# Two modulated transformer layers, the second with top-two routed experts

A Trainium2 kernel in raw Bass, and a series of changes to it. Each change is traced through the code, then its result is given.

SP, Pool, ACT, DVE and PE each run a loop over `B` = 4 batches, and each batch has `NPH` = 8 phases. `phase_end` closes a phase: an engine adds one to `s_phase` and waits for `b * (5 * NPH) + 5 * (ph + 1)`, so 40 increments make a batch. SP loads `x` and `mod` at the top of a batch, moves head data through `parts_d` and `mrow_d`, and stores `x` to `base_d` and `t2` to `flat_d` at the end. To close the last phase SP only increments `s_phase`, and it does the matching wait at the top of the next batch or after the loop. After the loop the SBUF from `arena` upward is reused by the `later` tensors, and token rows are scattered to expert slots, multiplied and combined.

## The inputs

The reference program's inputs, by name, type and shape:

~~~text
L0_attn_x: float32 [4, 1024, 256]
L0_attn_wq: float32 [256, 256]
L0_attn_wk: float32 [256, 256]
L0_attn_wv: float32 [256, 256]
L0_ffn_w_gate: float32 [704, 256]
L0_ffn_w_up: float32 [704, 256]
L0_ffn_w_down: float32 [256, 704]
L0_c: float32 [4, 256]
L0_wmod: float32 [256, 1536]
L1_attn_W_attn: float32 [512, 256]
L1_attn_alpha: float32 []
L1_attn_beta: float32 []
L1_attn_gamma: float32 []
L1_ffn_ln1_g: float32 [256]
L1_ffn_ln1_b: float32 [256]
L1_ffn_ln2_g: float32 [256]
L1_ffn_ln2_b: float32 [256]
L1_ffn_Wq: float32 [256, 256]
L1_ffn_bq: float32 [256]
L1_ffn_Wk: float32 [256, 256]
L1_ffn_bk: float32 [256]
L1_ffn_Wv: float32 [256, 256]
L1_ffn_bv: float32 [256]
L1_ffn_Wp: float32 [256, 256]
L1_ffn_bp: float32 [256]
L1_ffn_gate_W: float32 [256, 8]
L1_ffn_gate_b: float32 [8]
L1_ffn_exp_W1: float32 [8, 256, 1024]
L1_ffn_exp_b1: float32 [8, 1024]
L1_ffn_exp_W2: float32 [8, 1024, 256]
L1_ffn_exp_b2: float32 [8, 256]
L1_c: float32 [4, 256]
L1_wmod: float32 [256, 1536]
~~~

## The kernel

This version passes the check below. Parts that the changes do not touch are left out, as marked.

~~~python
from contextlib import ExitStack
import concourse.bass as bass
from concourse import mybir
F32 = mybir.dt.float32
BF16 = mybir.dt.bfloat16
I32 = mybir.dt.int32
U32 = mybir.dt.uint32
ALU = mybir.AluOpType
ACT = mybir.ActivationFunctionType
AX = mybir.AxisListType
P = 128
B, T, D = 4, 1024, 256
TT = T // P
KC = D // P
BANK = 512
INNER = 704
IC = -(-INNER // P)
IW = [min(P, INNER - P * c) for c in range(IC)]
WP = 88
WG = INNER // WP
FPB = 16
MODS = 6
SA, CA, GA, SB, CB, GB = range(MODS)
NHEAD, HD = 16, 16
HG = 4
GROUPS = NHEAD // HG
NE, HID = 8, 1024
EPS = 1e-5
NEG = -1.0e30
SHRINK = 1.0 - 2.0 ** -24
SCALE0 = D ** -0.5
SCALE1 = HD ** -0.5
V_BANKS = (0, 2)
A_BANKS = (4, 5)
O_BANKS = (6, 7)
Q_PART = (0, 0, 1, 1, 0, 2)
K_PART = (0, 1, 0, 1, 2, 0)
NPART = 3
STACK = HD * len(Q_PART)
UNITS = HG * TT
CHUNKS = T // BANK
STEPS = [(qc, kt) for qc in range(CHUNKS) for kt in range((qc + 1) * BANK // P)]
PIECES = HG * len(STEPS)
ER = 8
YB, TB = 6, 7
TILES = (2 * B * T // P + NE - 1 + 1) // 2 * 2
SLOTS = TILES * P
HC = HID // P
CB_SLOTS = 4
NTT = B * TT
class Side:
    def __init__(self, eng, full, free, banks, per_batch, batch):
        self.eng, self.full, self.free, self.banks = eng, full, free, banks
        self.per_batch, self.batch, self.n = per_batch, batch, 0
    def bank(self):
        return self.banks[self.n % len(self.banks)]
    def wait_free(self):
        if self.n >= len(self.banks):
            self.eng.wait_ge(self.free, self.batch * self.per_batch + (self.n + 1 - len(self.banks)))
    def wait_full(self):
        self.eng.wait_ge(self.full, self.batch * self.per_batch + (self.n + 1))
    def next(self, k=1):
        self.n += k
        assert self.n <= self.per_batch
def build(nc, A, out):
    ctx = ExitStack()
    with ctx:
        def sb(name, shape, dt=F32):
            return ctx.enter_context(nc.sbuf_tensor(name, shape, dt))
        def sem(name):
            return ctx.enter_context(nc.semaphore(name))
        ident = sb("ident", [P, P])
        ones = sb("ones", [P, P])
        upto = sb("upto", [P, P])
        top_v = sb("top_v", [P, NTT, 2])
        top_i = sb("top_i", [P, NTT, 2])
        arena = nc.sbuf_base
        w0 = sb("w0_qkv", [P, 3, KC, D])
        wgu = sb("w0_gate_up", [P, 2, KC, INNER])
        wdn = sb("w0_down", [P, IC, D])
        wa = sb("w1_attn", [P, KC, 2 * D])
        w1 = sb("w1_qkvp", [P, 4, KC, D])
        gate_w = sb("gate_w", [P, KC, NE])
        rows = sb("rows", [P, 6, D])
        gate_b = sb("gate_b", [P, NE])
        bqk = sb("bqk", [P, 2, KC])
        abg = sb("abg", [P, 3])
        identb = sb("identb", [P, P], BF16)
        mask_q = sb("mask_q", [P, P], BF16)
        mask_k = sb("mask_k", [P, P], BF16)
        cnt = sb("cnt", [P, TT])
        mhalf = sb("mhalf", [P, TT])
        eps = sb("eps", [P, TT])
        zero = sb("zero", [P, D])
        downto = sb("downto", [P, P])
        cT = sb("cT", [P, 2, KC, B])
        cs = sb("cs", [P, 2, KC, B])
        mod = sb("mod", [P, 2, MODS, D])
        x = sb("x", [P, TT, D])
        h = sb("h", [P, TT, D])
        hT = sb("hT", [P, KC, T])
        t1 = sb("t1", [P, TT * D])
        t2 = sb("t2", [P, TT * D])
        t3 = sb("t3", [P, TT * D])
        qT = sb("qT", [P, KC, T])
        kT = sb("kT", [P, KC, T])
        v = sb("v", [P, TT, D])
        E = sb("E", [P, 2, T])
        ET = sb("ET", [P, 2, TT, P])
        st = sb("st", [P, TT, 6])
        mv = sb("mv", [P, TT, 2])
        rstd = sb("rstd", [P, TT])
        am = sb("am", [P, P])
        sc = sb("sc", [P, P])
        rs = sb("rs", [P, P])
        nb = sb("nb", [P, TT])
        mneg = sb("mneg", [P, TT])
        rsum = sb("rsum", [P, TT])
        rinv = sb("rinv", [P, TT])
        tx = sb("tx", [P, 2, D])
        qs = [z[:].rearrange(r).bitcast(BF16).rearrange("p (g t) -> p g t", g=HG)
              for z, r in ((qT, "p c t -> p (c t)"), (E, "p c t -> p (c t)"))]
        ks = [z[:].rearrange(r).bitcast(BF16).rearrange("p (g t) -> p g t", g=HG)
              for z, r in ((kT, "p c t -> p (c t)"), (ET, "p a b c -> p (a b c)"))]
        er = sb("er", [P, ER, BANK])
        vg = sb("vg", [P, 2, TT, HG, 32])
        y = sb("y", [P, TT, D])
        yT = sb("yT", [P, BANK])
        parts = sb("parts", [P, 2, NPART, BANK], BF16)
        qf = sb("qf", [P, 2, BANK])
        mcol = sb("mcol", [P, UNITS])
        mres = sb("mres", [UNITS, P])
        mrow = sb("mrow", [UNITS, NPART, P], BF16)
        rinv4 = sb("rinv4", [P, 4, HG])
        cg = sb("cg", [P, TT])
        lg = sb("lg", [P, TT, NE])
        m8 = sb("m8", [P, TT, NE])
        i8 = sb("i8", [P, TT, NE], U32)
        qT_flat = qT[:].rearrange("p c t -> p (c t)")
        kT_flat = kT[:].rearrange("p c t -> p (c t)")
        place = [arena]
        def later(name, shape, dt=F32, at=None):
            size = 2 if dt == BF16 else 4
            for n in shape[1:]:
                size *= n
            where = place[0] if at is None else at
            if at is None:
                place[0] += (size + 31) // 32 * 32
            return nc.alloc_sbuf_tensor_at(name, shape, dt, offset=where)
        W1s = later("W1s", [P, NE, KC, HID])
        W2s = later("W2s", [P, NE, HC, D])
        b1s = later("b1s", [NPART, NE, HID], BF16)
        b2s = later("b2s", [NPART, NE, D], BF16)
        ones3 = later("ones3", [NPART, P], BF16)
        xg = later("xg", [P, 2, D])
        xgT = later("xgT", [P, 2, D])
        mid_at = place[0]
        mid = later("mid", [P, 2, HID])
        midT = later("midT", [P, 2, HID])
        fl = later("fl", [P, 2, TT, D], at=mid_at)
        cmb = later("cmb", [P, 3, CB_SLOTS, D], at=mid_at)
        yo = later("yo", [P, 2, D])
        gb4 = later("gb4", [P, B, D])
        strict = later("strict", [P, P])
        iota_e = later("iota_e", [P, NE])
        iota_t = later("iota_t", [P, TILES])
        iota_n = later("iota_n", [P, NTT])
        hot1 = later("hot1", [P, NTT, NE])
        hot2 = later("hot2", [P, NTT, NE])
        hot = later("hot", [P, NTT, NE])
        tot = later("tot", [P, NTT, NE])
        scan_a = later("scan_a", [P, NTT, NE])
        scan_b = later("scan_b", [P, NTT, NE])
        cmp_n = later("cmp_n", [P, NE, NTT])
        cmp_t = later("cmp_t", [P, TILES, NE])
        ntile = later("ntile", [P, NE])
        cum_a = later("cum_a", [P, NE])
        cum_b = later("cum_b", [P, NE])
        first = later("first", [P, NE])
        te_f = later("te_f", [P, TILES])
        te_i = later("te_i", [P, TILES], I32)
        slot_f = later("slot_f", [P, 2, NTT])
        slot_i = later("slot_i", [P, 2, NTT], I32)
        wdiff = later("wdiff", [P, NTT])
        wt = later("wt", [P, 2, NTT])
        assert place[0] <= nc.sbuf_usable_end
        ps = ctx.enter_context(nc.psum_tensor("ps", [P, 8, BANK], F32))
        def bank2(n):
            return ps[:, n:n + 2].rearrange("p a n -> p (a n)")
        def wmod_piece(i):
            buf = (t2[:], t3[:], h[:].rearrange("p t d -> p (t d)"))[i // 2]
            return buf[:, (i % 2) * KC * BANK:(i % 2 + 1) * KC * BANK].rearrange("p (c n) -> p c n", c=KC)
        MP = MODS * D // BANK
        def raw_weight(buf, m):
            if m < 2:
                return buf[0:WP, 0:WG * D].rearrange("p (g n) -> p g n", n=D)
            return buf[:, 0:KC * INNER].rearrange("p (g n) -> p g n", n=INNER)
        BR = NE * (HC + KC)
        braw = er[0:BR, 0, 0:P]
        bres = er[0:BR, 1, 0:P]
        bpart = parts[0:BR, 0, :, 0:P]
        bias_d = nc.dram_tensor("bias_d", [NPART, BR, P], BF16).ap()
        mod_d = nc.dram_tensor("mod_d", [B, 2 * MODS * D], F32).ap()
        parts_d = nc.dram_tensor("parts_d", [2, NPART, D, T], BF16).ap()
        mrow_d = nc.dram_tensor("mrow_d", [NPART, UNITS, P], BF16).ap()
        base_d = nc.dram_tensor("base_d", [B, T, D], F32).ap()
        flat_d = nc.dram_tensor("flat_d", [B, T, D], F32).ap()
        xs_d = nc.dram_tensor("xs_d", [SLOTS, D], F32).ap()
        ys_d = nc.dram_tensor("ys_d", [SLOTS, D], F32).ap()
        s_w = sem("weights_in")
        s_const = sem("constants_made")
        s_wld = sem("ffn_weight_in")
        s_wq = sem("ffn_weight_quantised")
        s_wt = sem("ffn_weight_turned")
        s_wc = sem("ffn_weight_copied")
        s_cs = sem("silu_c_made")
        s_modp = sem("mod_summed")
        s_modw = sem("mod_rows_made")
        s_mods = sem("mod_stored")
        s_phase = sem("phase_ended")
        s_x = sem("batch_in")
        s_out = sem("batch_out")
        s_mv = sem("moments_made")
        s_rstd = sem("rstd_made")
        s_h = sem("tokens_made")
        v_full, v_free = sem("v_slot_full"), sem("v_slot_free")
        a_full, a_free = sem("a_slot_full"), sem("a_slot_free")
        o_full, o_free = sem("o_slot_full"), sem("o_slot_free")
        s_scores = sem("scores_ready")
        s_bias = sem("exp_bias_ready")
        s_exp = sem("exp_done")
        s_masked = sem("exp_masked")
        s_silu = sem("silu_done")
        s_hid = sem("hidden_made")
        s_split = sem("q_k_rounded")
        s_parts = sem("parts_made")
        s_pout = [sem("parts0_stored"), sem("parts1_stored")]
        s_stack = [sem("stack0_in"), sem("stack1_in")]
        s_vg = sem("group_values_made")
        s_one = sem("stack_ones_made")
        t_full, t_free = sem("turned_full"), sem("turned_free")
        s_mrow = sem("maximum_parts_made")
        s_mst = sem("maximum_stored")
        s_min = sem("maximum_in")
        s_av = sem("piece_used")
        s_yT = sem("products_copied")
        s_prefix = sem("prefix_made")
        s_maxed = sem("maxima_made")
        s_vf = sem("values_made")
        s_yh = sem("heads_done")
        s_store = sem("rows_made")
        s_braw = sem("expert_bias_in")
        s_bsplit = sem("expert_bias_split")
        s_bst = sem("expert_bias_stored")
        s_zeros = sem("rows_zeroed")
        s_wexp = sem("expert_weights_in")
        s_mconst = sem("expert_constants_made")
        s_hot = sem("hot_made")
        s_counts = sem("counts_made")
        s_route = sem("route_made")
        s_wdiff = sem("logits_subtracted")
        s_wexpd = sem("logits_exponent")
        s_fl = [sem("flat0_in"), sem("flat1_in")]
        s_sent = [sem("rows0_sent"), sem("rows1_sent")]
        s_xg = [sem("x0_in"), sem("x1_in")]
        s_tx, s_xTc = sem("x_turned"), sem("x_copied")
        s_mid, s_gelu = sem("mid_summed"), sem("gelu_done")
        s_tm, s_midT = sem("mid_turned"), sem("mid_copied")
        s_y2, s_yo = sem("expert_out_summed"), sem("expert_out_copied")
        s_ys = [sem("y0_stored"), sem("y1_stored")]
        s_got = [sem(f"rows_got{k}") for k in range(CB_SLOTS)]
        s_rest = [sem(f"rest_in{k}") for k in range(CB_SLOTS)]
        s_cmb = sem("rows_combined")
        s_fin = [sem(f"result_stored{k}") for k in range(CB_SLOTS)]
        s_bout = sem("rows_stored")
        W_TOTAL = 16 * (9 + 6 + 1 + 2 + 3 + 2 + 2 * MP)
        NPH = 8
        PIECES_A = 2 * GROUPS * PIECES
        V_PB = 2 + 2 * TT + 2 + 2 * GROUPS * UNITS
        A_L0 = 4 + 8 + sum(-(-(j + 1) // 4) for j in range(TT)) + 4 + 2 * TT
        A_PB = A_L0 + 4 + 8 + 4 + 8 + 4 + 4 + PIECES_A
        O_PB = 2 * TT + TT + TT + 1
        H_PB = 6
        LN_PB = 6
        T_PH = 3 * GROUPS
        block = ctx.enter_context(nc.Block())
        def phase_end(eng, b, ph):
            if eng is nc.sync:
                eng.sem_inc(s_phase, 1)
            else:
                eng.drain().then_inc(s_phase, 1)
            eng.wait_ge(s_phase, b * (5 * NPH) + 5 * (ph + 1))
        @block.sync
        def _(sp):
            def result_out(t):
                sp.wait_ge(s_cmb, t + 1)
                sp.dma_start(out[t // TT, t % TT * P:(t % TT + 1) * P], cmb[:, 2, t % CB_SLOTS])\
                  .then_inc(s_fin[t % CB_SLOTS], 16)
            for name, dst in (("wq", w0[:, 0]), ("wk", w0[:, 1]), ("wv", w0[:, 2]), ("wa", wa[:]),
                              ("Wq", w1[:, 0]), ("Wk", w1[:, 1]), ("Wv", w1[:, 2]), ("Wp", w1[:, 3]),
                              ("gate_W", gate_w[:])):
                sp.dma_start(dst, A[name].rearrange("(c p) n -> p c n", p=P)).then_inc(s_w, 16)
            for i, name in enumerate(("ln1_g", "ln1_b", "ln2_g", "ln2_b", "bv", "bp")):
                sp.dma_start(rows[:, i, :], A[name].partition_broadcast(P)).then_inc(s_w, 16)
            sp.dma_start(gate_b[:], A["gate_b"].partition_broadcast(P)).then_inc(s_w, 16)
            for i, name in enumerate(("bq", "bk")):
                sp.dma_start(bqk[:, i, :], A[name].rearrange("(c p) -> p c", p=P),
                             allow_slow_non_contiguous=True).then_inc(s_w, 16)
            for i, name in enumerate(("alpha", "beta", "gamma")):
                sp.dma_start(abg[:, i:i + 1], A[name].partition_broadcast(P)).then_inc(s_w, 16)
            for L in range(2):
                sp.dma_start(cT[:, L], A[f"cT{L}"].rearrange("(c p) b -> p c b", p=P)).then_inc(s_w, 16)
                for i in range(MP):
                    sp.dma_start(wmod_piece(L * MP + i), A[f"wmod{L}"].rearrange("(c p) n -> p c n", p=P)[
                        :, :, i * BANK:(i + 1) * BANK]).then_inc(s_w, 16)
            sp.dma_start(er[0:NE * HC, 0, 0:P], A["b1"].rearrange("e (c p) -> (e c) p", p=P)).then_inc(s_braw, 16)
            sp.dma_start(er[NE * HC:BR, 0, 0:P], A["b2"].rearrange("e (c p) -> (e c) p", p=P)).then_inc(s_braw, 16)
            for m, name in enumerate(("w_gate", "w_up", "w_down")):
                if m:
                    sp.wait_ge(s_wq, m)
                sp.dma_start(raw_weight(t1, m), A[name].rearrange("(g p) n -> p g n", p=WP if m < 2 else P))\
                  .then_inc(s_wld, 16)
            sp.wait_ge(s_modw, 1)
            sp.dma_start(mod_d, mod[0:B].rearrange("b l m d -> b (l m d)")).then_inc(s_mods, 16)
            sp.wait_ge(s_bsplit, 1)
            sp.dma_start(bias_d.rearrange("n r p -> r n p"), bpart).then_inc(s_bst, 16)
            sp.wait_ge(s_bst, 16)
            sp.wait_ge(s_mods, 16)
            sp.wait_ge(s_wc, 3)
            sp.wait_ge(s_const, 1)
            sp.dma_start(xs_d.rearrange("(t p) d -> p t d", p=P),
                         zero[:].unsqueeze(1).broadcast_to([P, TILES, D])).then_inc(s_zeros, 16)
            with sp.Fori(0, B) as b:
                sp.wait_ge(s_phase, b * (5 * NPH))
                sp.dma_start(x[:], A["x"][bass.ds(b, 1)].rearrange("o (t p) d -> p (o t) d", p=P)).then_inc(s_x, 16)
                sp.dma_start(mod[:].rearrange("p l m d -> p (l m d)"),
                             mod_d[bass.ds(b, 1)].rearrange("o m -> (o m)").partition_broadcast(P)).then_inc(s_x, 16)
                for ph in range(4):
                    phase_end(sp, b, ph)
                def heads(i):
                    for n in range(8):
                        k, m, half = n // 4, n // 2 % 2, n % 2
                        sp.wait_ge(s_parts, i * 8 + (n + 1))
                        sp.dma_start(parts_d[k].rearrange("n (m p) t -> m p n t", p=P)[
                            m, :, :, half * BANK:(half + 1) * BANK], parts[:, n % 2]).then_inc(s_pout[n % 2], 16)
                    for p in s_pout:
                        sp.wait_ge(p, i * 64 + 64)
                    for g in range(GROUPS):
                        if g >= 2:
                            sp.wait_ge(s_av, i * (GROUPS * PIECES) + (g - 1) * PIECES)
                        for k, rows_of, dst in ((0, Q_PART, qs), (1, K_PART, ks)):
                            for r, part in enumerate(rows_of):
                                sp.dma_start(dst[g % 2][r * HD:(r + 1) * HD],
                                             parts_d[k, part, g * HG * HD:(g + 1) * HG * HD].rearrange(
                                                 "(g d) t -> d g t", d=HD)).then_inc(s_stack[g % 2], 16)
                        if g >= 1:
                            maxima(i, g - 1)
                    maxima(i, GROUPS - 1)
                def maxima(i, g):
                    sp.wait_ge(s_mrow, i * GROUPS + (g + 1))
                    sp.dma_start(mrow_d.rearrange("n u q -> u n q"), mrow[:]).then_inc(s_mst, 16)
                    sp.wait_ge(s_mst, i * (16 * GROUPS) + 16 * (g + 1))
                    sp.dma_start(qs[g % 2][STACK:STACK + NPART],
                                 mrow_d.rearrange("n (g t) q -> n g (t q)", g=HG)).then_inc(s_min, 16)
                heads(b * 2)
                phase_end(sp, b, 4)
                phase_end(sp, b, 5)
                heads(b * 2 + 1)
                phase_end(sp, b, 6)
                sp.wait_ge(s_store, b * 2 + 1)
                sp.dma_start(base_d[bass.ds(b, 1)].rearrange("o (t p) d -> p (o t) d", p=P), x[:]).then_inc(s_bout, 16)
                sp.wait_ge(s_store, b * 2 + 2)
                sp.dma_start(flat_d[bass.ds(b, 1)].rearrange("o (t p) d -> p (o t) d", p=P),
                             t2[:].rearrange("p (t d) -> p t d", d=D)).then_inc(s_bout, 16)
                sp.wait_ge(s_bout, (b + 1) * 32)
                sp.sem_inc(s_phase, 1)
            sp.wait_ge(s_phase, B * (5 * NPH))
            for c in range(B):
                if c >= 2:
                    sp.wait_ge(s_sent[c % 2], 32 * TT * (c // 2))
                sp.dma_start(fl[:, c % 2], flat_d[c].rearrange("(t p) d -> p t d", p=P)).then_inc(s_fl[c % 2], 16)
                if c == 1:
                    sp.dma_start(b1s[:].rearrange("n e h -> n (e h)"),
                                 bias_d.rearrange("n r p -> n (r p)")[:, 0:NE * HID]).then_inc(s_wexp, 16)
                    sp.dma_start(b2s[:].rearrange("n e h -> n (e h)"),
                                 bias_d.rearrange("n r p -> n (r p)")[:, NE * HID:]).then_inc(s_wexp, 16)
                    sp.dma_start(gb4[:], mod_d[:, (MODS + GB) * D:(MODS + GB + 1) * D].partition_broadcast(P))\
                      .then_inc(s_wexp, 16)
                    for e in range(NE):
                        sp.dma_start(W1s[:, e], A["W1"][e].rearrange("(c p) n -> p c n", p=P)).then_inc(s_wexp, 16)
                        sp.dma_start(W2s[:, e], A["W2"][e].rearrange("(c p) n -> p c n", p=P)).then_inc(s_wexp, 16)
            for p in s_sent:
                sp.wait_ge(p, 32 * TT * (B // 2))
            def x_in(j, half, k):
                sp.dma_start(xg[:, k], xs_d[bass.ds(j * P, P)] if not isinstance(j, int) else xs_d[j * P:(j + 1) * P])\
                  .then_inc(s_xg[k], 16)
            def y_out(j, half, k):
                sp.wait_ge(s_yo, j + 1)
                sp.dma_start(ys_d[bass.ds(j * P, P)] if not isinstance(j, int) else ys_d[j * P:(j + 1) * P], yo[:, k])\
                  .then_inc(s_ys[k], 16)
            def sp_pair(half, last=False):
                for k in range(2):
                    j = half * 2 + k
                    if not last:
                        sp.wait_ge(s_tx, j + 1)
                        x_in(j + 2, half + 1, k)
                    y_out(j, half, k)
            x_in(0, 0, 0)
            x_in(1, 0, 1)
            with sp.Fori(0, TILES // 2 - 1) as half:
                sp_pair(half)
            sp_pair(TILES // 2 - 1, last=True)
            for t in range(NTT):
                k, r = t % CB_SLOTS, t // CB_SLOTS
                if r:
                    sp.wait_ge(s_fin[k], 16 * r)
                else:
                    for q in range(2):
                        sp.wait_ge(s_ys[q], 16 * (TILES // 2))
                sp.dma_start(cmb[:, 2, k], base_d[t // TT, t % TT * P:(t % TT + 1) * P]).then_inc(s_rest[k], 16)
                if t >= 2:
                    result_out(t - 2)
            result_out(NTT - 2)
            result_out(NTT - 1)
            for k in range(CB_SLOTS):
                sp.wait_ge(s_fin[k], 16 * (NTT // CB_SLOTS))
        @block.gpsimd
        def _(pool):
            pool.memset(ident[:], 0.0)
            pool.memset(identb[:], 0.0)
            pool.memset(ones[:], 1.0)
            pool.memset(upto[:], 1.0)
            pool.memset(mask_q[:], 0.0)
            pool.memset(mask_k[:], 0.0)
            pool.memset(mhalf[:], -0.5)
            pool.memset(eps[:], EPS)
            pool.memset(zero[:], 0.0)
            pool.memset(downto[:], 1.0)
            pool.memset(vg[:], 0.0)
            pool.iota(cnt[:], [[P, TT]], base=1, channel_multiplier=1, allow_small_or_imprecise_dtypes=True)
            pool.drain()
            for m in (ident, identb):
                pool.affine_select(out=m[:], in_=m[:], compare_op=ALU.not_equal, fill=1.0, base=0,
                                   pattern=[[-1, P]], channel_multiplier=1)
            pool.affine_select(out=upto[:], in_=upto[:], compare_op=ALU.is_ge, fill=0.0, base=0,
                               pattern=[[1, P]], channel_multiplier=-1)
            pool.affine_select(out=downto[:], in_=downto[:], compare_op=ALU.is_ge, fill=0.0, base=0,
                               pattern=[[-1, P]], channel_multiplier=1)
            for g in range(2):
                pool.memset(vg[:, g, :, :, HD:HD + 1], 1.0)
            pool.affine_select(out=mask_q[:], in_=mask_q[:], compare_op=ALU.is_ge, fill=NEG, base=0,
                               pattern=[[-1, P]], channel_multiplier=1)
            pool.affine_select(out=mask_k[:], in_=mask_k[:], compare_op=ALU.is_ge, fill=NEG, base=0,
                               pattern=[[1, P]], channel_multiplier=-1)
            pool.drain().then_inc(s_const, 1)
            def roots(b, n):
                pool.wait_ge(s_mv, b * LN_PB + (n + 1))
                pool.tensor_tensor(rstd[:], mv[:, :, 1], eps[:], ALU.add)
                pool.drain()
                pool.tensor_tensor(rstd[:], rstd[:], mhalf[:], ALU.pow)
                pool.drain().then_inc(s_rstd, 1)
            with pool.Fori(0, B) as b:
                roots(b, 0)
                phase_end(pool, b, 0)
                for j in range(TT):
                    pool.wait_ge(s_exp, b * TT + (j + 1))
                    blk = E[:, j % 2, j * P:(j + 1) * P]
                    pool.tensor_tensor(blk, blk, downto[:], ALU.mult).then_inc(s_masked, 1)
                phase_end(pool, b, 1)
                roots(b, 1)
                phase_end(pool, b, 2)
                roots(b, 2)
                phase_end(pool, b, 3)
                def heads(i, values):
                    for g in range(GROUPS):
                        if g >= 2:
                            pool.wait_ge(s_av, i * (GROUPS * PIECES) + (g - 1) * PIECES)
                        w = HG * HD
                        for t in range(TT):
                            pool.tensor_tensor(vg[:, g % 2, t, :, 0:HD],
                                               values[:, t, g * w:(g + 1) * w].rearrange("p (g d) -> p g d", d=HD),
                                               zero[:, 0:w].rearrange("p (g d) -> p g d", d=HD), ALU.add)
                        pool.drain().then_inc(s_vg, 1)
                pre = t1[:].rearrange("p (t d) -> p t d", d=D)
                for t in range(1, TT):
                    pool.tensor_tensor(pre[:, t], pre[:, t - 1] if t > 1 else h[:, 0], h[:, t - 1] if t > 1 else zero[:],
                                       ALU.add)
                    pool.drain()
                pool.drain().then_inc(s_prefix, 1)
                for k in ks:
                    pool.memset(k[STACK:STACK + NPART], 1.0)
                pool.drain().then_inc(s_one, 1)
                heads(b * 2, h)
                phase_end(pool, b, 4)
                roots(b, 3)
                roots(b, 4)
                phase_end(pool, b, 5)
                pool.wait_ge(s_vf, b + 1)
                heads(b * 2 + 1, v)
                phase_end(pool, b, 6)
                roots(b, 5)
                phase_end(pool, b, 7)
            pool.iota(iota_e[:], [[1, NE]], base=0, channel_multiplier=0, allow_small_or_imprecise_dtypes=True)
            pool.iota(iota_t[:], [[1, TILES]], base=0, channel_multiplier=0, allow_small_or_imprecise_dtypes=True)
            pool.iota(iota_n[:], [[P, NTT]], base=0, channel_multiplier=0, allow_small_or_imprecise_dtypes=True)
            pool.memset(ones3[:], 1.0)
            pool.drain().then_inc(s_mconst, 1)
            pool.wait_ge(s_route, 1)
            pool.wait_ge(s_zeros, 16)
            for c in range(B):
                pool.wait_ge(s_fl[c % 2], 16 * (c // 2 + 1))
                for t in range(TT):
                    for n in range(2):
                        tile = c * TT + t
                        pool.indirect_dma_start(
                            xs_d, bass.IndirectOffsetOnAxis(ap=slot_i[:, n, tile:tile + 1], axis=0),
                            fl[:, c % 2, t], None).then_inc(s_sent[c % 2], 16)
            for t in range(NTT):
                k, r = t % CB_SLOTS, t // CB_SLOTS
                if r:
                    pool.wait_ge(s_cmb, t - CB_SLOTS + 1)
                else:
                    for q in range(2):
                        pool.wait_ge(s_ys[q], 16 * (TILES // 2))
                for n in range(2):
                    pool.indirect_dma_start(
                        cmb[:, n, k], None, ys_d,
                        bass.IndirectOffsetOnAxis(ap=slot_i[:, n, t:t + 1], axis=0)).then_inc(s_got[k], 16)
        @block.scalar
        def _(act):
            act.wait_ge(s_w, W_TOTAL)
            act.activation(cs[:], cT[:], ACT.Silu).then_inc(s_cs, 1)
            for m in range(3):
                act.wait_ge(s_wt, m + 1)
                if m < 2:
                    for c in range(KC):
                        act.copy(wgu[:, m, c, 0:5 * WP], ps[:, 2 * c, 0:5 * WP])
                        act.copy(wgu[:, m, c, 5 * WP:], ps[:, 2 * c + 1, 0:(WG - 5) * WP])
                else:
                    for c in range(IC):
                        act.copy(wdn[0:IW[c], c], ps[0:IW[c], c // 2, c % 2 * D:c % 2 * D + D])
                act.drain().then_inc(s_wc, 1)
            with act.Fori(0, B) as b:
                a = Side(act, a_full, a_free, A_BANKS, A_PB, b)
                vs = Side(act, v_full, v_free, V_BANKS, V_PB, b)
                def turned(dst):
                    for c in range(KC):
                        for half in range(T // BANK):
                            a.wait_full()
                            act.copy(dst[:, c, half * BANK:(half + 1) * BANK], ps[:, a.bank()]).then_inc(a_free, 1)
                            a.next()
# ... lines 552 to 555 left out
                def exp(j):
                    act.wait_ge(s_bias, b * TT + (j + 1))
                    act.activation(E[:, j % 2], bank2(V_BANKS[j % 2]), ACT.Exp, bias=nb[:, j:j + 1], scale=SCALE0,
                                   accum_out=rsum[:, j:j + 1]).then_inc(s_exp, 1)
# ... lines 560 to 589 left out
                def heads(i, biased):
                    for n in range(8):
# ... lines 592 to 599 left out
                        act.drain().then_inc(s_split, 1)
                        act.sem_inc(a_free, 1)
                        a.next()
                    for g in range(GROUPS):
# ... lines 604 to 625 left out
            def x_copy(j, k):
                act.wait_ge(s_tx, j + 1)
                act.copy(xgT[:, k], ps[:, 4 + k, 0:D]).then_inc(s_xTc, 1)
            def gelu(j, k, early=False):
                act.wait_ge(s_mid, j + 1)
                if not early:
                    act.wait_ge(s_tm, j - 1)
                act.activation(mid[:, k], bank2(0), ACT.Gelu).then_inc(s_gelu, 1)
# ... lines 634 to 646 left out
        def _(dve):
# ... lines 648 to 669 left out
                def spread(s):
                    return s.unsqueeze(2).broadcast_to([p, n, FPB])
# ... lines 672 to 702 left out
                def blocks(buf):
                    return buf[0:p, 0:n * FPB].rearrange("p (n k) -> p n k", k=FPB)
# ... lines 705 to 708 left out
            with dve.Fori(0, B) as b:
# ... lines 710 to 724 left out
                def affine(dst, src, scale, shift):
                    dve.tensor_tensor(dst, src, scale.unsqueeze(1).broadcast_to(tiles), ALU.mult)
                    dve.drain()
                    dve.tensor_tensor(dst, dst, shift.unsqueeze(1).broadcast_to(tiles), ALU.add)
                    dve.drain()
# ... lines 730 to 739 left out
                def bias(j):
                    dve.wait_ge(s_scores, b * TT + (j + 1))
                    dve.reduce_max(mneg[:, j:j + 1], bank2(V_BANKS[j % 2]), AX.X, negate=True)
                    dve.drain()
                    dve.tensor_scalar(nb[:, j:j + 1], mneg[:, j:j + 1], SCALE0, None, ALU.mult).then_inc(s_bias, 1)
                def gated(t, part, factor, gate):
                    y = tx[:, t % 2]
                    dve.scalar_tensor_tensor(out=y, in0=part, scalar=factor, in1=gate, op0=ALU.mult, op1=ALU.mult)\
                       .then_inc(o_free, 1)
                    dve.drain()
                    dve.tensor_tensor(x[:, t], x[:, t], y, ALU.add)
# ... lines 751 to 778 left out
                    def blocks(ap):
                        return ap.rearrange("p (n k) -> p n k", k=FPB)
# ... lines 781 to 786 left out
                def ffn_out(t):
                    os.wait_full()
                    y = tx[:, t % 2]
                    dve.tensor_tensor(y, ps[:, os.bank(), 0:D], mod[:, 0, GB], ALU.mult).then_inc(o_free, 1)
                    os.next()
                    dve.drain()
                    dve.tensor_tensor(x[:, t], x[:, t], y, ALU.add)
# ... lines 794 to 814 left out
                    def max_unit(m):
                        n = P * (m % TT + 1)
                        vs.wait_full()
                        dve.reduce_max(mcol[:, m:m + 1], bank2(vs.bank())[:, 0:n], AX.X, negate=True)\
                           .then_inc(v_free, 1)
                        vs.next()
# ... lines 821 to 833 left out
                    def copy_products(g, qc):
                        steps = sum(c <= qc for c, _ in STEPS)
                        dve.wait_ge(s_av, i * (GROUPS * PIECES) + (g * PIECES + steps * HG))
                        dve.tensor_copy(yT[:], ps[:, YB]).then_inc(s_yT, 1)
# ... lines 838 to 917 left out
                dve.drain().then_inc(s_store, 1)
                dve.sem_inc(s_h, 1)
                os.wait_full()
                dve.tensor_tensor(lg[:], ps[:, os.bank(), 0:TT * NE].rearrange("p (t e) -> p t e", e=NE),
# ... lines 922 to 997 left out
            def mid_copy(j, k, early=False):
                dve.wait_ge(s_tm, j + 1)
                if not early:
                    dve.wait_ge(s_y2, j - 1)
                dve.tensor_copy(midT[:, k], bank2(2)).then_inc(s_midT, 1)
            def y_copy(j, half, k, early=False):
                dve.wait_ge(s_y2, j + 1)
                if not early:
                    dve.wait_ge(s_ys[k], half * 16)
                dve.tensor_copy(yo[:, k], ps[:, 6 + k, 0:D]).then_inc(s_yo, 1)
# ... lines 1008 to 1063 left out
                def turn(src):
                    for c in range(KC):
                        for half in range(T // BANK):
                            a.wait_free()
                            for i in range(4):
                                mm = pe.transpose(ps[:, a.bank(), i * P:(i + 1) * P],
                                                  src[:, 4 * half + i, c * P:(c + 1) * P], ident[:])
                            mm.then_inc(a_full, 1)
                            a.next()
                def project(w, c0=0):
                    for m in range(KC):
                        for half in range(T // BANK):
                            a.wait_free()
                            for c in range(KC):
                                mm = pe.matmul(ps[:, a.bank()], w[:, c, c0 + m * P:c0 + (m + 1) * P],
                                               hT[:, c, half * BANK:(half + 1) * BANK],
                                               start=(c == 0), stop=(c == KC - 1))
                            mm.then_inc(a_full, 1)
                            a.next()
                def values(w):
                    for i in range(2):
                        vs.wait_free()
                        for t in range(4):
                            for c in range(KC):
                                mm = pe.matmul(bank2(vs.bank())[:, t * D:(t + 1) * D],
                                               hT[:, c, (4 * i + t) * P:(4 * i + t + 1) * P], w[:, c],
                                               start=(c == 0), stop=(c == KC - 1))
                        mm.then_inc(v_full, 1)
                        vs.next()
# ... lines 1093 to 1132 left out
                def gate_up(t):
                    for m in range(2):
                        vs.wait_free()
                        for lo, hi in ((0, BANK), (BANK, INNER)):
                            for c in range(KC):
                                mm = pe.matmul(bank2(vs.bank())[:, lo:hi], hT[:, c, t * P:(t + 1) * P],
                                               wgu[:, m, c, lo:hi], start=(c == 0), stop=(c == KC - 1))
                        mm.then_inc(v_full, 1)
                        vs.next()
# ... lines 1142 to 1205 left out
                    def turn_wait():
                        turns[0] += 1
                        if turns[0] > 1:
                            pe.wait_ge(t_free, i * T_PH + (turns[0] - 1))
                    def turn_maxima(g):
                        turn_wait()
                        pe.wait_ge(s_maxed, i * GROUPS + (g + 1))
                        pe.transpose(ps[0:UNITS, TB, 0:P], mcol[:], ident[:]).then_inc(t_full, 1)
                    def turn_products(g, qc):
                        turn_wait()
                        pe.wait_ge(s_yT, i * (GROUPS * CHUNKS) + (g * CHUNKS + qc + 1))
                        for t in range(4):
                            mm = pe.transpose(ps[:, TB, t * P:(t + 1) * P], yT[:, t * P:(t + 1) * P], ident[:])
                        mm.then_inc(t_full, 1)
# ... lines 1220 to 1293 left out
            def expert(j):
                return pe.value_load(te_i[0:1, bass.ds(j, 1)] if not isinstance(j, int) else te_i[0:1, j:j + 1],
                                     min_val=0, max_val=NE - 1)
# ... lines 1297 to 1315 left out
            def turn_mid(j, k, early=False):
                pe.wait_ge(s_gelu, j + 1)
                if not (early and k == 0):
                    pe.wait_ge(s_midT, j)
                for c in range(HC):
                    mm = pe.transpose(bank2(2)[:, c * P:(c + 1) * P], mid[:, k, c * P:(c + 1) * P], ident[:])
                mm.then_inc(s_tm, 1)
            def down(j, k, early=False):
                e = expert(j)
                pe.wait_ge(s_midT, j + 1)
                if not early:
                    pe.wait_ge(s_yo, j - 1)
                w = W2s[:, bass.ds(e, 1)].rearrange("p o c n -> p (o c) n")
                for c in range(HC):
                    pe.matmul(ps[:, 6 + k, 0:D], midT[:, k, c * P:(c + 1) * P], w[:, c], start=(c == 0), stop=False)
                pe.matmul(ps[:, 6 + k, 0:D], ones3[:], b2s[:, bass.ds(e, 1)].rearrange("p o n -> p (o n)"),
                          start=False, stop=True).then_inc(s_y2, 1)
# ... lines 1333 to 1351 left out
_NAMES = {
# ... lines 1353 to 1359 left out
_TURNED = {"wq": "L0_attn_wq", "wk": "L0_attn_wk", "wv": "L0_attn_wv", "wa": "L1_attn_W_attn",
           "cT0": "L0_c", "cT1": "L1_c"}
_SCALARS = {"alpha": "L1_attn_alpha", "beta": "L1_attn_beta", "gamma": "L1_attn_gamma"}
def lay_out(np, inputs):
    a = {k: np.ascontiguousarray(inputs[n]) for k, n in _NAMES.items()}
    a.update({k: np.ascontiguousarray(np.asarray(inputs[n]).T) for k, n in _TURNED.items()})
    a.update({k: np.asarray(inputs[n]).reshape(1) for k, n in _SCALARS.items()})
    return a
def kernel(**inputs):
    import numpy as np
    import concourse.bacc as bacc
    from concourse.bass_utils import run_bass_kernel_spmd
    nc = bacc.Bacc("TRN2", target_bir_lowering=False, num_devices=1)
    arrays = {f"in_{k}": v for k, v in lay_out(np, inputs).items()}
    aps = {k[3:]: nc.dram_tensor(k, v.shape, mybir.dt.from_np(v.dtype), kind="ExternalInput").ap()
           for k, v in arrays.items()}
    out = nc.dram_tensor("out_y", (B, T, D), F32, kind="ExternalOutput").ap()
    build(nc, aps, out)
    return run_bass_kernel_spmd(nc, [arrays], core_ids=[0]).results[0]["out_y"]
~~~

## The check

Each version is built for the chip and then run in the instruction-level simulator with its race detector on. The run must end, and the outputs must be finite and agree with the reference within bounds. A version can fail by a data race (a PSUM bank conflict among them), a semaphore race, a deadlock, NaN or inf, wrong values, a read of memory that it has not written, or a refusal by the build. The simulator fills memory that was never written with NaN and refuses most reads of bytes that still belong to an earlier tile.

## Change 1, to the kernel above

~~~diff
--- before.py
+++ after.py
@@ -218,6 +218,7 @@
         s_modw = sem("mod_rows_made")
         s_mods = sem("mod_stored")
         s_phase = sem("phase_ended")
+        s_seen = sem("batch_end_seen")
         s_x = sem("batch_in")
         s_out = sem("batch_out")
         s_mv = sem("moments_made")
@@ -331,7 +332,6 @@
             sp.dma_start(xs_d.rearrange("(t p) d -> p t d", p=P),
                          zero[:].unsqueeze(1).broadcast_to([P, TILES, D])).then_inc(s_zeros, 16)
             with sp.Fori(0, B) as b:
-                sp.wait_ge(s_phase, b * (5 * NPH))
                 sp.dma_start(x[:], A["x"][bass.ds(b, 1)].rearrange("o (t p) d -> p (o t) d", p=P)).then_inc(s_x, 16)
                 sp.dma_start(mod[:].rearrange("p l m d -> p (l m d)"),
                              mod_d[bass.ds(b, 1)].rearrange("o m -> (o m)").partition_broadcast(P)).then_inc(s_x, 16)
@@ -372,8 +372,8 @@
                 sp.wait_ge(s_store, b * 2 + 2)
                 sp.dma_start(flat_d[bass.ds(b, 1)].rearrange("o (t p) d -> p (o t) d", p=P),
                              t2[:].rearrange("p (t d) -> p t d", d=D)).then_inc(s_bout, 16)
-                sp.wait_ge(s_bout, (b + 1) * 32)
                 sp.sem_inc(s_phase, 1)
+            sp.wait_ge(s_bout, B * 32)
             sp.wait_ge(s_phase, B * (5 * NPH))
             for c in range(B):
                 if c >= 2:
~~~

The change deletes SP's loop-top wait on `s_phase`, moves its `s_bout` wait from inside the batch loop to after it, and declares a semaphore `s_seen` that nothing uses. Two things are to be checked: whether the store to `base_d` has finished reading `x` before the next batch's load writes it, and whether each `s_phase` threshold is reached only after all five engines have ended that phase.

The store `sp.dma_start(base_d[bass.ds(b, 1)]` reads `x`, and the next trip's `sp.dma_start(x[:], A["x"]` writes it. SP no longer waits on `s_bout` between them. Both go out on SP's queue over 128 partitions, and the Trainium skill's page "DMA: Bandwidth & Descriptors" says that within one queue of one DMA engine an earlier descriptor has finished reading when a later one completes. That rule is all the order left here; no semaphore carries it.

After phase 6 of batch 0, `s_phase` stands at 35, and phase 7 waits for 40. SP adds one with `sp.sem_inc(s_phase, 1)`, meets no wait, issues the loads, and adds another in `phase_end(sp, b, ph)` for phase 0 of batch 1 before waiting for 45. From DVE it has needed only `s_store` at 2, which DVE raises before its own phase increment.

SP's two increments and one each from Pool, ACT and PE make 35 + 5 = 40. ACT's wait for 40 can therefore pass while DVE is still in phase 7, and DVE's increment counts towards the wrong phase.

Verdict: it fails with a semaphore race.

Result: the version failed with a semaphore race.

~~~text
SemaphoreRace: DVE (I-7034) increments semaphore 110:phase_ended from 40 to 41 and is not ordered after Activation (I-4568)'s wait for it >= 40, which can be met by Pool (I-922) (incremented it to 36), SP (I-443) (incremented it to 37), SP (I-147) (incremented it to 39), PE (I-12478) (incremented it to 40) and also by SP (I-443) (incremented it to 37), SP (I-147) (incremented it to 39), PE (I-12478) (incremented it to 40) and this update: on hardware the wait may pass after either.
~~~

## Change 2, to the kernel above

~~~diff
--- before.py
+++ after.py
@@ -218,6 +218,7 @@
         s_modw = sem("mod_rows_made")
         s_mods = sem("mod_stored")
         s_phase = sem("phase_ended")
+        s_seen = sem("batch_end_seen")
         s_x = sem("batch_in")
         s_out = sem("batch_out")
         s_mv = sem("moments_made")
@@ -331,7 +332,6 @@
             sp.dma_start(xs_d.rearrange("(t p) d -> p t d", p=P),
                          zero[:].unsqueeze(1).broadcast_to([P, TILES, D])).then_inc(s_zeros, 16)
             with sp.Fori(0, B) as b:
-                sp.wait_ge(s_phase, b * (5 * NPH))
                 sp.dma_start(x[:], A["x"][bass.ds(b, 1)].rearrange("o (t p) d -> p (o t) d", p=P)).then_inc(s_x, 16)
                 sp.dma_start(mod[:].rearrange("p l m d -> p (l m d)"),
                              mod_d[bass.ds(b, 1)].rearrange("o m -> (o m)").partition_broadcast(P)).then_inc(s_x, 16)
~~~

The change deletes SP's wait on `s_phase` at the top of the batch loop and declares a semaphore `s_seen` that nothing uses. Two things are to be checked: whether every access to `x` and `mod` by the other engines is ordered before the next batch's loads, and whether SP's `s_phase` increment in `phase_end(sp, b, 0)` can count only towards its own batch's phase.

SP's own store to `base_d` reads `x`, and `sp.wait_ge(s_bout, (b + 1) * 32)` holds SP until both stores, 16 each, have landed. `sp.wait_ge(s_store, b * 2 + 2)` adds DVE's work up to that count. For the rest of phase 7, on any engine, SP waits on nothing before it loads `x` and `mod`. Pool's share, `roots(b, 5)`, uses only `mv`, `eps`, `rstd` and `mhalf` and does not meet the loads.

After phase 6 of batch 0 the count is 35, and every engine closing phase 7 through `phase_end` waits for 40. SP's closing `sp.sem_inc(s_phase, 1)` is its phase 7 share. It then enters batch 1, issues two loads and, in `phase_end(sp, b, ph)` with `ph` = 0, increments again before waiting for 45.

So SP can supply two of the five increments that lead from 35 to 40, with Pool, ACT and PE supplying three. DVE's is not needed: ACT's wait for 40 can pass with DVE still inside phase 7. The phase 0 increment of batch 1 has counted towards phase 7 of batch 0.

Verdict: it fails with a semaphore race.

Result: the version failed with a semaphore race.

~~~text
SemaphoreRace: DVE (I-7038) increments semaphore 110:phase_ended from 40 to 41 and is not ordered after Activation (I-4572)'s wait for it >= 40, which can be met by Pool (I-926) (incremented it to 36), SP (I-448) (incremented it to 38), SP (I-147) (incremented it to 39), PE (I-12482) (incremented it to 40) and also by SP (I-448) (incremented it to 38), SP (I-147) (incremented it to 39), PE (I-12482) (incremented it to 40) and this update: on hardware the wait may pass after either.
~~~

## Change 3, to the kernel above

~~~diff
--- before.py
+++ after.py
@@ -218,6 +218,7 @@
         s_modw = sem("mod_rows_made")
         s_mods = sem("mod_stored")
         s_phase = sem("phase_ended")
+        s_seen = sem("batch_end_seen")
         s_x = sem("batch_in")
         s_out = sem("batch_out")
         s_mv = sem("moments_made")
@@ -331,7 +332,6 @@
             sp.dma_start(xs_d.rearrange("(t p) d -> p t d", p=P),
                          zero[:].unsqueeze(1).broadcast_to([P, TILES, D])).then_inc(s_zeros, 16)
             with sp.Fori(0, B) as b:
-                sp.wait_ge(s_phase, b * (5 * NPH))
                 sp.dma_start(x[:], A["x"][bass.ds(b, 1)].rearrange("o (t p) d -> p (o t) d", p=P)).then_inc(s_x, 16)
                 sp.dma_start(mod[:].rearrange("p l m d -> p (l m d)"),
                              mod_d[bass.ds(b, 1)].rearrange("o m -> (o m)").partition_broadcast(P)).then_inc(s_x, 16)
@@ -373,8 +373,8 @@
                 sp.dma_start(flat_d[bass.ds(b, 1)].rearrange("o (t p) d -> p (o t) d", p=P),
                              t2[:].rearrange("p (t d) -> p t d", d=D)).then_inc(s_bout, 16)
                 sp.wait_ge(s_bout, (b + 1) * 32)
-                sp.sem_inc(s_phase, 1)
-            sp.wait_ge(s_phase, B * (5 * NPH))
+                phase_end(sp, b, 7)
+                sp.sem_inc(s_seen, 1)
             for c in range(B):
                 if c >= 2:
                     sp.wait_ge(s_sent[c % 2], 32 * TT * (c // 2))
~~~

The change replaces SP's loop-top and post-loop waits on `s_phase` and its closing increment with `phase_end(sp, b, 7)`, followed by an increment of the new semaphore `s_seen`. Two things are to be checked: whether SP still adds exactly one `s_phase` increment per phase, and whether the wait inside `phase_end` orders the next `x` and `mod` loads, and the post-loop loads, after all engines' last phase.

In one batch SP calls `phase_end` for `ph` 0 to 3 in the loop, then for 4, 5 and 6, and now for 7. For `nc.sync` each call does one `eng.sem_inc(s_phase, 1)`, and the separate closing increment is gone. That is 8 from SP and 40 from five engines per batch, which is what the thresholds count. `s_seen` climbs to 4 with no wait on it, so it holds nobody up.

The wait inside `phase_end(sp, b, 7)` is for `b * 40 + 40`. That equals the removed loop-top threshold of the following trip, and for `b` = 3 it is 160, the removed `B * (5 * NPH)`. At `b` = 0 the removed wait asked for 0.

The other engines add their share through `eng.drain().then_inc(s_phase, 1)`, and the Trainium skill's page "PSUM — Partial Sum Buffer" says that a drain waits for the engine to go fully idle. SP cannot reach phase 0 of the next batch before this wait, so its next increment cannot stand in for another engine's. The next `x` and `mod` loads, and the loads after the loop, follow everyone's phase 7.

Verdict: it passes the check.

Result: the version passed the check.

## Change 4, on top of change 3

This one passes the check and is taken as given; later changes start from it.

~~~diff
--- before.py
+++ after.py
@@ -332,6 +332,8 @@
             sp.dma_start(xs_d.rearrange("(t p) d -> p t d", p=P),
                          zero[:].unsqueeze(1).broadcast_to([P, TILES, D])).then_inc(s_zeros, 16)
             with sp.Fori(0, B) as b:
+                sp.wait_ge(s_phase, b * (5 * NPH))
+                sp.wait_ge(s_bout, b * 32)
                 sp.dma_start(x[:], A["x"][bass.ds(b, 1)].rearrange("o (t p) d -> p (o t) d", p=P)).then_inc(s_x, 16)
                 sp.dma_start(mod[:].rearrange("p l m d -> p (l m d)"),
                              mod_d[bass.ds(b, 1)].rearrange("o m -> (o m)").partition_broadcast(P)).then_inc(s_x, 16)
~~~

## Change 5, on top of change 4

~~~diff
--- before.py
+++ after.py
@@ -333,7 +333,6 @@
                          zero[:].unsqueeze(1).broadcast_to([P, TILES, D])).then_inc(s_zeros, 16)
             with sp.Fori(0, B) as b:
                 sp.wait_ge(s_phase, b * (5 * NPH))
-                sp.wait_ge(s_bout, b * 32)
                 sp.dma_start(x[:], A["x"][bass.ds(b, 1)].rearrange("o (t p) d -> p (o t) d", p=P)).then_inc(s_x, 16)
                 sp.dma_start(mod[:].rearrange("p l m d -> p (l m d)"),
                              mod_d[bass.ds(b, 1)].rearrange("o m -> (o m)").partition_broadcast(P)).then_inc(s_x, 16)
~~~

The change deletes SP's wait on `s_bout` at the top of the batch loop and keeps the wait on `s_phase` there. Two things are to be checked: whether the `s_bout` wait at the end of each batch covers both stores before `x` is loaded again, and whether the remaining `s_phase` wait and `phase_end(sp, b, 7)` order that load after the other engines' last accesses to `x` and `mod`.

Each batch issues two stores that raise `s_bout`, one from `x` to `base_d` and one from `t2` to `flat_d`, 16 each. Before it closes the batch SP still executes `sp.wait_ge(s_bout, (b + 1) * 32)`. With 32 per batch and no store of the following batch issued yet, that count is reached only when both stores of every batch so far have landed. The deleted wait asked for `b * 32` at the next top, the number already seen. The load that overwrites `x` comes later in SP's program, so both reads are over.

For the other engines, `phase_end(sp, b, 7)` adds SP's one increment and waits for `b * 40 + 40`: 40, 80, 120, 160. SP has not started its next phase 0, so its 8 increments per batch leave 32 that must come from the other four. They arrive through `eng.drain().then_inc(s_phase, 1)`, behind each engine's phase 7 work on `x` and `mod`.

The loop-top `sp.wait_ge(s_phase, b * (5 * NPH))` asks for the same count and passes at once. Both loads are ordered after those accesses.

Verdict: it passes the check.

Result: the version passed the check.
